# A change to a kernel

A Trainium2 kernel in raw Bass. Each change is traced through the code before it is run; then its result is given, and at the end why.

## The inputs

From the reference program:

~~~python
kernel_name = 'mk_hybrid_d2_jaxref_r8_10b596'
~~~

The reference program's inputs, by name, type and shape:

~~~text
L0_attn_a_x: float32 [1, 2048, 128]
L0_attn_a_W_in: float32 [3072, 128]
L0_attn_a_b_in: float32 [3072]
L0_attn_a_W_out: float32 [128, 1024]
L0_attn_a_b_out: float32 [128]
L0_attn_b_qkv_w: float32 [384, 128]
L0_attn_b_qkv_b: float32 [384]
L0_attn_b_kn_g: float32 [8]
L0_attn_b_kn_b: float32 [8]
L0_attn_b_vn_g: float32 [8]
L0_attn_b_vn_b: float32 [8]
L0_attn_b_temperature: float32 [16, 1, 1]
L0_attn_b_attn_bias: float32 [16, 8, 8]
L0_attn_b_p1_w: float32 [128, 128]
L0_attn_b_p1_b: float32 [128]
L0_attn_b_p2_w: float32 [128, 128]
L0_attn_b_p2_b: float32 [128]
L0_ffn_gate_w1: float32 [128, 128]
L0_ffn_gate_b1: float32 [128]
L0_ffn_gate_w2: float32 [8, 128]
L0_ffn_gate_b2: float32 [8]
L0_ffn_W1: float32 [512, 128]
L0_ffn_b1: float32 [512]
L0_ffn_W2: float32 [128, 512]
L0_ffn_b2: float32 [128]
L0_ffn_TW1: float32 [8, 512, 128]
L0_ffn_Tb1: float32 [8, 512]
L0_ffn_TW2: float32 [8, 128, 512]
L0_ffn_Tb2: float32 [8, 128]
L1_attn_a_Wq: float32 [128, 128]
L1_attn_a_bq: float32 [128]
L1_attn_a_Wk: float32 [128, 128]
L1_attn_a_bk: float32 [128]
L1_attn_a_Wv: float32 [128, 128]
L1_attn_a_bv: float32 [128]
L1_attn_a_Wo: float32 [128, 128]
L1_attn_a_bo: float32 [128]
L1_attn_b_ln_g: float32 [128]
L1_attn_b_ln_b: float32 [128]
L1_attn_b_qkv_w: float32 [384, 128]
L1_attn_b_qkv_b: float32 [384]
L1_attn_b_gate_w: float32 [128, 128]
L1_attn_b_gate_b: float32 [128]
L1_attn_b_proj_w: float32 [128, 128]
L1_attn_b_proj_b: float32 [128]
L1_ffn_W_r: float32 [128, 128]
L1_ffn_W_k: float32 [128, 128]
L1_ffn_W_v: float32 [128, 128]
L1_ffn_mu_r: float32 [128]
L1_ffn_mu_k: float32 [128]
~~~

## The kernel

This version passes the check below. Parts that the changes do not touch are left out, as marked.

~~~python
from contextlib import ExitStack
import numpy as np
import concourse.bass as bass
from concourse import mybir
ALU = mybir.AluOpType
ACT = mybir.ActivationFunctionType
AX_X = mybir.AxisListType.X
F32 = mybir.dt.float32
F32R = mybir.dt.float32r
BF16 = mybir.dt.bfloat16
P = 128
T = 2048
CW = 512
NC = T // CW
NT = T // P
EPS = 1e-5
HEADS = 16
# ... lines 18 to 20 left out
    def sb(self, name, shape, dt=F32):
        return self.stack.enter_context(self.nc.sbuf_tensor(f"{self.prefix}_{name}", shape, dt))
    def ps(self, name, shape, dt=F32):
        return self.stack.enter_context(self.nc.psum_tensor(f"{self.prefix}_{name}", shape, dt))
    def sem(self, name):
        return self.stack.enter_context(self.nc.semaphore(f"{self.prefix}_{name}"))
def chunk(c):
    return slice(c * CW, (c + 1) * CW)
def tile(t):
    return slice(t * P, (t + 1) * P)
class Norm:
    def __init__(self, scope):
        self.mean, self.centred, self.squared, self.var, self.std, self.diag, self.spread, self.out, self.recip = (
            scope.sem(n) for n in ("mean", "centred", "squared", "var", "std", "diag", "spread", "out", "recip"))
        self.runs = 0
def layernorm(nc, norm, const, x, out):
    b = NC * norm.runs
    norm.runs += 1
    with ExitStack() as stack:
        s = Scope(nc, stack, f"ln{norm.runs}")
        cen = s.sb("centred", [P, T])
        sq = s.sb("squared", [P, T])
        std = s.sb("std", [P, NC, 4])
        rstd = s.sb("rstd", [P, NC, 4])
        diag = s.sb("diag", [P, NC, 4, P])
        spread = s.ps("spread", [P, NC, CW])
        var = s.ps("var", [P, NC, CW])
        with nc.Block(no_gpsimd_drain=True) as block:
            @block.tensor
            def _(pe):
                def variances(c):
                    pe.wait_ge(norm.squared, b + c + 1)
                    for j in range(4):
                        last = nc.tensor.matmul(var[:, c, j:j + 1], sq[:, tile(4 * c + j)], const["mean"][:, 0:1],
                                                start=True, stop=True)
                    last.then_inc(norm.var, 1)
                def spread_out(c):
                    pe.wait_ge(norm.diag, b + c + 1)
                    nc.tensor.matmul(spread[:, c], const["ones"][:], diag[:, c].rearrange("p j q -> p (j q)"),
                                     start=True, stop=True).then_inc(norm.spread, 1)
                for c in range(NC):
                    nc.tensor.matmul(spread[:, c], const["mean"][:], x[:, chunk(c)],
                                     start=True, stop=True).then_inc(norm.mean, 1)
                variances(0)
                for c in range(1, NC):
                    variances(c)
                    spread_out(c - 1)
                spread_out(NC - 1)
            @block.scalar
            def _(act):
                def square(c):
                    act.wait_ge(norm.centred, b + c + 1)
                    nc.scalar.activation(sq[:, chunk(c)], cen[:, chunk(c)], ACT.Square).then_inc(norm.squared, 1)
                def root(c):
                    act.wait_ge(norm.var, b + c + 1)
                    nc.scalar.activation(std[:, c], var[:, c, 0:4], ACT.Sqrt, bias=const["eps"][:]).then_inc(norm.std, 1)
                square(0)
                for c in range(1, NC):
                    square(c)
                    root(c - 1)
                root(NC - 1)
            @block.vector
            def _(dve):
                def diagonal(c):
                    dve.wait_ge(norm.std, b + c + 1)
                    nc.vector.reciprocal(rstd[:, c], std[:, c]).then_inc(norm.recip, 1)
                    dve.wait_ge(norm.recip, b + c + 1)
                    nc.vector.tensor_tensor(diag[:, c], const["ident"][:, None, :].broadcast_to([P, 4, P]),
                                            rstd[:, c, :, None].broadcast_to([P, 4, P]),
                                            ALU.mult).then_inc(norm.diag, 1)
                def scale(c):
                    dve.wait_ge(norm.spread, b + c + 1)
                    dve.wait_ge(norm.centred, b + c + 1)
                    nc.vector.tensor_tensor(out[:, chunk(c)], spread[:, c], cen[:, chunk(c)],
                                            ALU.mult).then_inc(norm.out, 1)
                for c in range(NC):
                    dve.wait_ge(norm.mean, b + c + 1)
                    nc.vector.tensor_tensor(cen[:, chunk(c)], x[:, chunk(c)], spread[:, c],
                                            ALU.subtract).then_inc(norm.centred, 1)
                diagonal(0)
                for c in range(1, NC):
                    diagonal(c)
                    scale(c - 1)
# ... lines 104 to 110 stand in the diff
PAIR_COLS = 6 * P
def pair_schedule(following):
    ahead = {}
    def place(c, kts, items):
        for k, item in enumerate(items):
            ahead.setdefault((c, kts[k * len(kts) // len(items)]), []).append(item)
    place(0, range(0, 4), prepare(2))
    place(1, range(0, 4), maxima(2))
    place(1, [4], [TURN[2]])
    place(1, range(4, 8), prepare(3))
    place(2, range(0, 8), maxima(3))
    place(2, [8], [TURN[3]])
    if following:
        place(3, range(4, 8), prepare(0))
        place(3, range(8, 10), maxima(0))
        place(3, range(9, 11), prepare(1))
        place(3, [11], [TURN[0]])
        place(3, range(12, 16), maxima(1)[:8])
    plan = []
    for c in range(NC):
        keys = 4 * c + 4
        for kt in range(keys):
            plan.append(("score", "act", c, kt))
            if kt >= LAG:
                plan.append(("value", None, c, kt - LAG))
            elif c:
                plan.append(("value", None, c - 1, 4 * c + kt - LAG))
            if c and kt == DEN_STEP:
                plan.append(("den", "act", c - 1))
            if c and kt == OUT_STEP:
                plan.append(("out", "dve", c - 1))
            plan += ahead.get((c, kt), [])
    last = [TURN[1]] if following else []
    for item in [("value", None, NC - 1, NT - 2), ("value", None, NC - 1, NT - 1), ("den", "act", NC - 1),
                 ("out", "dve", NC - 1)]:
        plan += last[:2]
        last = last[2:]
        plan.append(item)
    return plan
def prepare(c):
# ... lines 151 to 157 stand in the diff
def added_to(c, kt):
    return (c, kt + 2) if c and kt < 2 else (c, kt)
def last_maximum(c):
    return maxima(c)[-1]
INCREMENTS = {
    "filled": lambda p: 1 if p[1] else 0,
    "dve_read": lambda p: 1 if p[1] == "dve" else 0,
    "act_read": lambda p: 1 if p[1] == "act" else 0,
# ... lines 166 to 172 stand in the diff
    "dve_added": lambda p: 1 if p[0] == "value" and p[3] % 2 == 1 and added_to(*p[2:]) == p[2:] else 0,
    "cleared": lambda p: 1 if p[0] == "value" and p[2:] == (0, 1) else 0,
    "rden_done": lambda p: 1 if p[0] == "den" else 0,
    "y_done": lambda p: 1 if p[0] == "den" else 0,
}
class Section:
    def __init__(self, plan, start, turn=None, i=0):
        self.plan, self.start, self.turn, self.i = plan, start, turn, i
        self.fills = [p for p in plan if p[1]]
        self.scores = [p for p in plan if p[0] == "score"]
    def within(self, i):
        return Section(self.plan, self.start, self.turn, i)
    def before(self, sem):
        return self.start[sem] + (self.i * self.turn[sem] if self.turn else 0)
    def after(self, sem, step, pos=None):
        at = self.plan.index(step) if step in self.plan else None
        if at is None or (pos is not None and at >= pos):
            return self.before(sem)
        return self.before(sem) + sum(INCREMENTS[sem](p) for p in self.plan[:at + 1])
def attention_a(nc, const, x, n, w_pairs, bias_pairs, value_bias, out_bias, trig):
    first_plan = prepare(0) + prepare(1) + maxima(0) + [TURN[0]] + maxima(1) + [TURN[1]]
    loop_plan = pair_schedule(True)
    last_plan = pair_schedule(False)
    per_turn = {sem: sum(inc(p) for p in loop_plan) for sem, inc in INCREMENTS.items()}
    at_loop = {sem: sum(inc(p) for p in first_plan) for sem, inc in INCREMENTS.items()}
    lead = Section(first_plan, {sem: 0 for sem in INCREMENTS})
    body = Section(loop_plan, at_loop, per_turn)
    tail = Section(last_plan, {sem: at_loop[sem] + (PAIRS - 1) * per_turn[sem] for sem in INCREMENTS})
    def run(eng, section_of):
        section_of(lead)
        with eng.Fori(0, PAIRS - 1) as i:
            section_of(body.within(i))
        section_of(tail)
    def first(c, kt):
        return max(0, kt - 4 * c) * P
    with ExitStack() as stack:
        s = Scope(nc, stack, "aa")
        w = s.sb("weights", [P, 5 * P])
        wo = s.sb("out_weights", [P, P])
        bias = s.sb("bias", [P, 4])
        vbias = s.sb("value_bias", [P, P])
        cos, sin = trig[:, 0], trig[:, 1]
        obias = s.sb("out_bias", [P, 1])
        t1 = s.sb("turned", [P, 2, CW])
        t2 = s.sb("straight", [P, 2, CW])
        y = s.sb("rotated", [P, 2, CW])
        q_hi = [s.sb(f"q_hi{h}", [P, T], F32R) for h in range(2)]
        q_lo = [s.sb(f"q_lo{h}", [KD + 1, T], F32R) for h in range(2)]
# ... lines 221 to 227 stand in the diff
        acc_p = s.sb("den_even", [P, 2, 2, CW])
        acc_d = s.sb("den_odd", [P, 2, 2, CW])
        zero = s.sb("zero", [P, 2])
        log_den = s.sb("log_den", [P, CW])
        rden = s.sb("rden", [P, CW])
        yv = s.sb("attended", [P, 2, CW])
        slot = s.ps("slot", [P, SLOTS, 2, CW])
        acc_y = s.ps("acc_y", [P, 2, CW])
        loaded = s.sem("weights_loaded")
        out_loaded = s.sem("out_weights_and_bias_loaded")
        filled = s.sem("slots_filled")
        dve_read = s.sem("slots_read_dve")
        act_read = s.sem("slots_read_act")
        turned = s.sem("rope_turned")
        rotated = s.sem("rope_rotated")
        hi_done = s.sem("hi_written")
        lo_done = s.sem("lo_written")
        max_done = s.sem("max_done")
        row_loaded = s.sem("max_rows_loaded")
        value_done = s.sem("value_products")
        pool_added = s.sem("added_even")
        dve_added = s.sem("added_odd")
        rden_done = s.sem("rden_done")
        y_done = s.sem("attended_done")
        prepared = s.sem("ones_and_zeros_prepared")
        cleared = s.sem("den_odd_cleared")
        x_biased = s.sem("x_biased")
        hi_rows = {0: slice(0, KD), 1: slice(KD, P)}
        def slot_of(sec, p):
            return slot[:, sec.fills.index(p) % SLOTS]
        def probs_of(sec, c, kt):
            return probs[:, sec.scores.index(("score", "act", c, kt)) % PROBS]
        with nc.Block(no_gpsimd_drain=True) as block:
            @block.sync
            def _(sp):
                def load(i):
                    sp.dma_start(w[:], w_pairs[:, bass.ts(i, PAIR_COLS)][:, 0:5 * P]).then_inc(loaded, 16)
                    sp.dma_start(bias[:], bias_pairs[:, bass.ts(i, 4)]).then_inc(loaded, 16)
                    sp.dma_start(vbias[:], value_bias[:, bass.ts(i, P)]).then_inc(loaded, 16)
                def load_out(i):
                    sp.dma_start(wo[:], w_pairs[:, bass.ts(i, PAIR_COLS)][:, 5 * P:]).then_inc(out_loaded, 16)
                load(0)
                sp.dma_start(obias[:], out_bias).then_inc(out_loaded, 16)
                load_out(0)
                def section(sec):
                    for p in sec.plan:
                        if p[0] == "turn":
                            c = p[2]
                            sp.wait_ge(act_read, sec.after("act_read", p))
                            for h in range(2):
                                dst = q_lo[h][KD:KD + 1, chunk(c)].rearrange("o (j q) -> o j q", j=4)
                                sp.dma_start(dst.bitcast(F32), rows[4 * h:4 * h + 4, c % 2, :].bitcast(F32))\
                                    .then_inc(row_loaded, 16)
                        elif p == ("v", "dve", NC - 1) and sec.turn:
                            sp.wait_ge(dve_read, sec.after("dve_read", p))
                            load(sec.i + 1)
                        elif p == ("out", "dve", NC - 1) and sec.turn:
                            sp.wait_ge(filled, sec.after("filled", p))
                            load_out(sec.i + 1)
                run(sp, section)
            @block.tensor
            def _(pe):
                pe.wait_ge(prepared, 3)
                def section(sec):
                    if sec is not lead:
                        pe.wait_ge(dve_read, sec.before("dve_read"))
                        pe.wait_ge(act_read, sec.before("act_read"))
                    for pos, p in enumerate(sec.plan):
                        kind = p[0]
                        if p[1]:
                            no = sec.fills.index(p)
                            if no >= SLOTS:
                                old = sec.fills[no - SLOTS]
                                if old[1] == "dve":
                                    pe.wait_ge(dve_read, sec.after("dve_read", old))
                                else:
                                    pe.wait_ge(act_read, sec.after("act_read", old))
                            sl = slot_of(sec, p)
                        if kind == "rope":
                            _, _, which, c = p
                            if c == 0 and which == 1:
                                pe.wait_ge(loaded, 48 if sec is lead else (sec.i + 2) * 48)
                            for b in range(2):
                                last = nc.tensor.matmul(sl[:, b], w[:, tile(2 * which + b)], n[:, chunk(c)],
                                                        start=True, stop=True)
                        elif kind == "v":
                            c = p[2]
                            for j in range(4):
# ... lines 316 to 333 stand in the diff
                            pe.wait_ge(max_done, sec.after("max_done", last_maximum(c), pos))
                            last = nc.tensor.transpose(sl[0:8, 0, 0:P], mx[:, c].rearrange("p h j -> p (h j)"),
                                                       const["ident"][:])
                        elif kind == "score":
                            _, _, c, kt = p
                            if kt == 0:
                                pe.wait_ge(row_loaded, sec.after("row_loaded", TURN[c], pos))
                                pe.wait_ge(lo_done, sec.after("lo_done", ("lo", None, 0, c), pos))
                            a = first(c, kt)
                            q0 = c * CW + a
                            m = CW - a
                            diagonal = kt >= 4 * c
                            for h in range(2):
                                nc.tensor.matmul(sl[:, h, a:], k_st[h][:, tile(kt)], q_hi[h][:, q0:q0 + m],
                                                 start=True, stop=False)
                                last = nc.tensor.matmul(sl[:, h, a:], k_one[h][:, tile(kt)], q_lo[h][:, q0:q0 + m],
                                                        start=False, stop=not diagonal)
                                if diagonal:
                                    last = nc.tensor.matmul(sl[:, h, a:a + P], const["ident_bf"][:],
                                                            const["mask_k"][:], start=False, stop=True)
                        elif kind == "value":
                            _, _, c, kt = p
                            pe.wait_ge(act_read, sec.after("act_read", ("score", "act", c, kt)))
                            if kt == 0:
                                pe.wait_ge(y_done, sec.after("y_done", ("den", "act", (c - 2) % NC), pos))
                            if kt == 4 * c:
                                pe.wait_ge(dve_read, sec.after("dve_read", ("v", "dve", c), pos))
                            a = first(c, kt)
                            for h in range(2):
                                last = nc.tensor.matmul(acc_y[KD * h:KD * h + KD, c % 2, a:],
                                                        v[:, kt, KD * h:KD * h + KD], probs_of(sec, c, kt)[:, h, a:],
                                                        start=(kt == 0), stop=(kt == 4 * c + 3))
                            last.then_inc(value_done, 1)
                        elif kind == "den":
                            c = p[2]
                            pe.wait_ge(pool_added, sec.after("pool_added", ("value", None, c, 4 * c + 2)))
                            pe.wait_ge(dve_added, sec.after("dve_added", ("value", None, c, 4 * c + 3)))
                            if c == 0:
                                pe.wait_ge(cleared, sec.after("cleared", ("value", None, 0, 1)))
                            for h in range(2):
                                o = sl[KD * h:KD * h + KD, 0]
                                nc.tensor.matmul(o, const["ones"][:, 0:KD], acc_p[:, c % 2, h], start=True, stop=False)
                                last = nc.tensor.matmul(o, const["ones"][:, 0:KD], acc_d[:, c % 2, h],
                                                        start=False, stop=True)
                        elif kind == "out":
                            c = p[2]
                            if c == 0:
                                pe.wait_ge(out_loaded, 16 + ((sec.i if sec.turn else PAIRS - 1) + 1) * 16)
                            pe.wait_ge(y_done, sec.after("y_done", ("den", "act", c)))
                            last = nc.tensor.matmul(sl[:, 0], wo[:], yv[:, c % 2], start=True, stop=True)
                        if p[1]:
                            last.then_inc(filled, 1)
                run(pe, section)
            @block.scalar
            def _(act):
                nc.scalar.preload_act_table_set("natural_log_exp_and_others")
                def section(sec):
                    for pos, p in enumerate(sec.plan):
                        if p[0] == "hi":
                            _, _, which, c = p
                            act.wait_ge(rotated, sec.after("rotated", ("rope", "dve", which, c)))
                            for h in range(2):
                                src = y[KD * h:KD * h + KD, which]
                                if which == 0:
                                    outs = (q_hi[h][0:KD, chunk(c)], q_hi[h][KD:P, chunk(c)])
                                else:
                                    outs = (k_st[h][hi_rows[h], chunk(c)], k_one[h][0:KD, chunk(c)])
                                for o in outs:
                                    nc.scalar.activation(o, src, ACT.Copy).then_inc(hi_done, 1)
                        if p[1] != "act":
                            continue
                        sl = slot_of(sec, p)
                        if p[0] == "turn":
                            c = p[2]
                            act.wait_ge(filled, sec.after("filled", p))
                            if sec is not lead:
                                act.wait_ge(row_loaded, sec.after("row_loaded", TURN[(c - 2) % NC], pos))
                            nc.scalar.activation(rows[:, c % 2], sl[0:8, 0, 0:P], ACT.Copy,
                                                 scale=-1.0).then_inc(act_read, 1)
                        elif p[0] == "den":
                            act.wait_ge(filled, sec.after("filled", p))
                            nc.scalar.activation(log_den[:], sl[:, 0], ACT.Ln).then_inc(act_read, 1)
# ... lines 416 to 418 left out
                        else:
# ... lines 420 to 433 left out
                            nc.scalar.activation(probs_of(sec, c, kt)[:, :, a:], sl[:, :, a:], ACT.Exp,
# ... lines 435 to 437 left out
            def _(pool):
                nc.gpsimd.memset(zero[:], 0.0).then_inc(prepared, 1)
                pool.wait_ge(prepared, 3)
                def section(sec):
                    adds, subtractions = sec.before("pool_added"), sec.before("lo_done")
                    for pos, p in enumerate(sec.plan):
# ... lines 444 to 451 left out
                            dst = acc_p[:, c % 2, :, a:]
                            if kt == 0 or (c and kt == 2):
                                pool.wait_ge(filled, sec.after("filled", ("den", "act", (c - 2) % NC), pos))
                            if kt == 0:
                                nc.gpsimd.tensor_tensor(dst, src, zero[:, :, None].broadcast_to([P, 2, CW]),
                                                        ALU.add).then_inc(pool_added, 1)
                            elif c and kt == 2:
                                nc.gpsimd.tensor_tensor(dst, probs_of(sec, c, 0), src,
                                                        ALU.add).then_inc(pool_added, 1)
                            else:
                                nc.gpsimd.tensor_tensor(dst, dst, src, ALU.add).then_inc(pool_added, 1)
                        elif p[0] == "lo":
                            _, _, which, c = p
                            pool.wait_ge(pool_added, adds)
                            for h in range(2):
                                pool.wait_ge(lo_done, subtractions)
                                subtractions = sec.after("lo_done", p) - 1 + h
                                pool.wait_ge(hi_done, sec.after("hi_done", ("hi", None, which, c)))
                                if which == 0:
                                    r = slice(KD * h, KD * h + KD)
                                    src_hi, o = q_hi[h][r, chunk(c)], q_lo[h][0:KD, chunk(c)]
                                else:
                                    src_hi, o = k_st[h][hi_rows[h], chunk(c)], k_st[h][hi_rows[1 - h], chunk(c)]
                                nc.gpsimd.tensor_tensor(o, y[KD * h:KD * h + KD, which], src_hi.bitcast(F32),
                                                        ALU.subtract).then_inc(lo_done, 1)
                run(pool, section)
            @block.vector
            def _(dve):
                for h in range(2):
                    nc.vector.memset(k_one[h][KD:KD + 1, :].bitcast(F32), 1.0).then_inc(prepared, 1)
                dve.wait_ge(out_loaded, 32)
                def section(sec):
                    def add(p, pos):
                        _, _, c, kt = p
                        dve.wait_ge(act_read, sec.after("act_read", ("score", "act", c, kt)))
                        dve.wait_ge(dve_added, sec.after("dve_added", p) - 1)
                        a = first(c, kt)
                        src = probs_of(sec, c, kt)[:, :, a:]
                        dst = acc_d[:, c % 2, :, a:]
                        if kt == 1:
                            nc.vector.memset(acc_d[:, c % 2, :, 0:a], 0.0).then_inc(cleared, 1)
                            nc.vector.tensor_copy(dst, src).then_inc(dve_added, 1)
                        elif kt == 3 and c:
                            dve.wait_ge(filled, sec.after("filled", ("den", "act", (c - 2) % NC), pos))
                            nc.vector.tensor_tensor(dst, probs_of(sec, c, 1), src, ALU.add).then_inc(dve_added, 1)
                        else:
                            nc.vector.tensor_tensor(dst, dst, src, ALU.add).then_inc(dve_added, 1)
                    for pos, p in enumerate(sec.plan):
                        kind = p[0]
                        if INCREMENTS["dve_added"](p):
                            add(p, pos)
                        if kind == "den":
                            c = p[2]
                            dve.wait_ge(rden_done, sec.after("rden_done", p))
                            dve.wait_ge(value_done, sec.after("value_done", ("value", None, c, 4 * c + 3)))
                            nc.vector.tensor_tensor(yv[:, c % 2], acc_y[:, c % 2], rden[:],
                                                    ALU.mult).then_inc(y_done, 1)
                        if p[1] != "dve":
                            continue
                        sl = slot_of(sec, p)
                        if kind == "rope":
                            _, _, which, c = p
                            if c == 0 and which == 1:
                                dve.wait_ge(loaded, 48 if sec is lead else (sec.i + 2) * 48)
                            dve.wait_ge(filled, sec.after("filled", p))
                            nc.vector.scalar_tensor_tensor(t1[:, which], sl[:, 1], bias[:, 2 * which + 1:2 * which + 2],
                                                           cos[:, chunk(c)], ALU.add, ALU.mult).then_inc(turned, 1)
                            nc.vector.scalar_tensor_tensor(t2[:, which], sl[:, 0], bias[:, 2 * which:2 * which + 1],
                                                           sin[:, chunk(c)], ALU.add, ALU.mult).then_inc(dve_read, 1)
                            dve.wait_ge(turned, sec.after("rotated", p))
                            dve.wait_ge(dve_read, sec.after("dve_read", p))
                            if not (sec is lead and c == 0):
                                dve.wait_ge(hi_done, sec.after("hi_done", ("hi", None, which, (c - 1) % NC), pos))
                                dve.wait_ge(lo_done, sec.after("lo_done", ("lo", None, which, (c - 1) % NC), pos))
                            nc.vector.tensor_tensor(y[:, which], t1[:, which], t2[:, which],
                                                    ALU.add).then_inc(rotated, 1)
                        elif kind == "v":
                            c = p[2]
                            dve.wait_ge(filled, sec.after("filled", p))
                            nc.vector.tensor_tensor(v[:, 4 * c:4 * c + 4], sl[:, 0].rearrange("p (t e) -> p t e", e=P),
# ... lines 532 to 548 stand in the diff
                            c = p[2]
                            dve.wait_ge(filled, sec.after("filled", p))
                            nc.vector.tensor_tensor(x[:, chunk(c)], sl[:, 0], x[:, chunk(c)],
                                                    ALU.add).then_inc(dve_read, 1)
                run(dve, section)
                dve.wait_ge(dve_read, tail.after("dve_read", ("out", "dve", NC - 1)))
                nc.vector.tensor_scalar(x[:], x[:], obias[:, 0:1], None, ALU.add).then_inc(x_biased, 1)
HD = P // HEADS
PARTS = 3
TERMS = [(0, 0), (0, 1), (1, 0), (0, 2), (2, 0), (1, 1)]
KROWS = len(TERMS) * HD
PAIRS_H = HEADS // 2
QUADS = HEADS // 4
GROUPS = NT * NC
def head_at(pos):
    return pos // 4 + 4 * (pos % 4)
def project_narrow(nc, n, wq, wk, wv, bq, bk, bv, q_stack, q_cleared, scratch, k_scratch, v_scratch):
    with ExitStack() as stack:
        s = Scope(nc, stack, "ph")
        full = s.sb("full", [P, 2, T])
        rest = s.sb("rest", [P, 2, T])
        parts = s.sb("parts", [P, 2, PARTS, T], BF16)
        v_pad = s.sb("values_padded", [P, NT, HEADS, 32])
        acc = s.ps("acc", [P, 8, CW])
        v_cleared = s.sem("v_cleared")
        v_stored = s.sem("v_stored")
        projected = s.sem("projected")
        full_done = s.sem("full_done")
        hi_done = s.sem("hi_done")
        rest_done = s.sem("rest_done")
        mid_done = s.sem("mid_done")
        lo_done = s.sem("lo_done")
        v_read = s.sem("v_read")
        stored = [s.sem(f"part{j}_stored") for j in range(PARTS)]
        stacked = [s.sem(f"{name}_stacked") for name in ("q", "k")]
        items = [(w, c) for c in range(NC) for w in range(2)]
        def stack_rows(eng, w, j):
            eng.wait_ge(stored[j], 32)
            src = scratch[w, j].rearrange("(pair par d) x -> par d pair x", par=2, d=HD)
            for t, term in enumerate(TERMS):
                if term[w] == j:
                    for par in range(2):
                        r = slice(64 * par + HD * t, 64 * par + HD * t + HD)
                        dst = q_stack[r] if w == 0 else k_scratch[par][HD * t:HD * t + HD]
                        eng.dma_start(dst, src[par]).then_inc(stacked[w], 16)
        with nc.Block(no_gpsimd_drain=True) as block:
            @block.tensor
            def _(pe):
                for i, (w, c) in enumerate(items):
                    nc.tensor.matmul(acc[:, i], (wq, wk)[w], n[:, chunk(c)], start=True,
                                     stop=True).then_inc(projected, 1)
                for g in range(4):
                    pe.wait_ge(full_done, g + 1)
                    for j in range(4):
                        last = nc.tensor.matmul(acc[:, g, tile(j)], n[:, tile(4 * g + j)], wv, start=True, stop=True)
                    last.then_inc(projected, 1)
            @block.vector
            def _(dve):
                for i, (w, c) in enumerate(items):
                    dve.wait_ge(projected, i + 1)
                    nc.vector.tensor_scalar(full[:, w, chunk(c)], acc[:, i], (bq, bk)[w], None,
                                            ALU.add).then_inc(full_done, 1)
                for i, (w, c) in enumerate(items):
                    dve.wait_ge(full_done, i + 1)
                    dve.wait_ge(hi_done, i + 1)
                    nc.vector.tensor_tensor(rest[:, w, chunk(c)], full[:, w, chunk(c)], parts[:, w, 0, chunk(c)],
                                            ALU.subtract).then_inc(rest_done, 1)
                for i, (w, c) in enumerate(items):
                    dve.wait_ge(rest_done, i + 1)
                    dve.wait_ge(mid_done, i + 1)
                    nc.vector.tensor_tensor(parts[:, w, 2, chunk(c)], rest[:, w, chunk(c)], parts[:, w, 1, chunk(c)],
                                            ALU.subtract).then_inc(lo_done, 1)
                dve.wait_ge(v_cleared, 1)
                for g in range(4):
                    dve.wait_ge(projected, 8 + g + 1)
                    for r in range(QUADS):
                        src = acc[:, g].rearrange("p (t j r d) -> p t j r d", t=4, j=4, r=4)[:, :, :, r]
                        shift = bv.rearrange("p (j r d) -> p j r d", j=4, r=4)[:, None, :, r].broadcast_to([P, 4, 4, HD])
                        nc.vector.tensor_tensor(v_pad[:, 4 * g:4 * g + 4, 4 * r:4 * r + 4, HD * r:HD * r + HD], src, shift,
                                                ALU.add).then_inc(v_read, 1)
# ... lines 629 to 654 left out
def softmax_over_heads(nc, const, x, att, q_stack, k_scratch, v_scratch, w_out, b_out):
# ... lines 656 to 658 left out
    SLOTS = 3
# ... lines 660 to 672 left out
    with ExitStack() as stack:
# ... lines 674 to 677 left out
        mx = s.sb("maxima", [P, 2, CW], BF16)
        ex = s.sb("exps", [P, 2, HEADS, CW])
        part = s.sb("part_sums", [P, 8, CW])
# ... lines 681 to 705 left out
        with nc.Block(no_gpsimd_drain=True) as block:
# ... lines 707 to 738 left out
            def _(pe):
                def fill(kind, g, j):
# ... lines 741 to 747 left out
                    sl = slot[:, no % SLOTS]
                    maxima_first = kind == "E" and j % 2 == 0
                    def less_maxima():
                        for e in range(2):
                            last = nc.tensor.matmul(sl[:, e], const["neg_ident_bf"][:], mx[:, g % 2],
                                                    start=maxima_first, stop=not maxima_first)
                        return last
                    def scores():
                        for e in range(2):
                            h = head_at(first_of(j) + 4 * e)
                            rows = slice(64 * e, 64 * e + KROWS)
                            last = nc.tensor.matmul(sl[:, e], k_tile[rows, g % K_BUFS, h],
# ... lines 760 to 786 left out
                def sum_up(g):
# ... lines 788 to 791 left out
                    for i in range(4):
                        last = nc.tensor.matmul(total[:], const["ident"][:], part[:, i], start=(i == 0), stop=(i == 3))
# ... lines 794 to 865 left out
            def _(dve):
                nc.vector.memset(k_tile[:], 0.0).then_inc(cleared, 1)
                def maxima(g):
# ... lines 869 to 872 left out
                    for k, m in enumerate((8, 4, 2, 1)):
                        if k:
                            dve.wait_ge(tree, 4 * g + k)
                        o = r[:, 0:m] if m > 1 else mx[:, g % 2:g % 2 + 1]
                        nc.vector.tensor_tensor(o, r[:, 0:m], r[:, m:2 * m], ALU.max).then_inc(tree, 1)
                def add_heads(g):
# ... lines 879 to 881 left out
                    for half in range(2):
                        dve.wait_ge(read, number["E", g, HALF * half + HALF - 1] + 1)
                        nc.vector.tensor_tensor(part[:, 4 * half:4 * half + 4], ex[:, b, 8 * half:8 * half + 4],
                                                ex[:, b, 8 * half + 4:8 * half + 8], ALU.add).then_inc(added, 1)
                    dve.wait_ge(added, ADDS * g + 2)
                    nc.vector.tensor_tensor(part[:, 0:4], part[:, 0:4], part[:, 4:8], ALU.add).then_inc(added, 1)
# ... lines 888 to 907 left out
def modulated_ffn(nc, const, x, n, w, vec):
    with ExitStack() as stack:
        s = Scope(nc, stack, f"ff{const['ffn_runs']}")
        const["ffn_runs"] += 1
# ... lines 912 to 934 left out
        with nc.Block(no_gpsimd_drain=True) as block:
# ... lines 936 to 982 left out
            def _(dve):
                dve.wait_ge(summed, NC)
                nc.vector.tensor_reduce(rmean[:, 0:1], rsum[:], AX_X, ALU.add).then_inc(averaged, 1)
# ... lines 986 to 988 left out
                nc.vector.tensor_scalar(spread[:], const["ones"][:], rmean[:, 1:2], None, ALU.mult).then_inc(averaged, 1)
# ... lines 990 to 995 left out
                nc.vector.tensor_reduce(mb[:], tmp[:], AX_X, ALU.add).then_inc(mixed_b, 1)
# ... lines 997 to 1015 left out
        self.runs = 0
def mix_ffn(nc, mix, const, x, n, w, mu):
# ... lines 1018 to 1022 left out
        old = s.sb("before", [P, 2, T])
# ... lines 1024 to 1076 left out
def channel_attention(nc, const, x, n, w, vec):
    with ExitStack() as stack:
# ... lines 1079 to 1111 left out
        with nc.Block(no_gpsimd_drain=True) as block:
# ... lines 1113 to 1143 left out
            def _(act):
                for half in range(2):
# ... lines 1146 to 1149 left out
                    nc.scalar.activation(std[:, t], var[:, t], ACT.Sqrt, bias=const["eps"][:],
# ... lines 1151 to 1155 left out
            def _(dve):
# ... lines 1157 to 1169 left out
                for half in range(2):
                    t = slice(HALF * half, HALF * half + HALF)
                    b = STEPS * half
                    nc.vector.tensor_reduce(mean[:, t], kv[:, t], AX_X, ALU.add).then_inc(step, 1)
# ... lines 1174 to 1178 left out
                    nc.vector.tensor_reduce(var[:, t], sq[:, t], AX_X, ALU.add).then_inc(step, 1)
# ... lines 1180 to 1207 left out
def gated_projections(nc, const, n, xn, w, vec, q, k, v_ext):
    with ExitStack() as stack:
# ... lines 1210 to 1235 left out
        with nc.Block(no_gpsimd_drain=True) as block:
            @block.tensor
            def _(pe):
                for c in range(NC):
                    nc.tensor.matmul(ps[:, c], w["gate"], n[:, chunk(c)], start=True, stop=True).then_inc(gate_ps, 1)
                for c in range(NC):
                    pe.wait_ge(gated, c + 1)
                    nc.tensor.matmul(ps[:, c], const["mean"][:], gate[:, chunk(c)], start=True, stop=True).then_inc(mean_ps, 1)
# ... lines 1244 to 1294 left out
def linear_attention(nc, const, x, q, k, v_ext, w, vec):
    with ExitStack() as stack:
# ... lines 1297 to 1336 left out
        with nc.Block(no_gpsimd_drain=True) as block:
# ... lines 1338 to 1355 left out
            def _(pe):
                pe.wait_ge(cleared, 1)
                def emit(step, base):
                    if has(step, base, 1):
# ... lines 1360 to 1369 left out
                        nc.tensor.transpose(kt_ps[:, 0:P], k_tile[:, b], const["ident"][:]).then_inc(turned, 1)
# ... lines 1371 to 1390 left out
                nc.tensor.matmul(st_ps[:, 0:2 * P], const["zero_bf"], const["zero_bf2"], start=True, stop=False,
# ... lines 1392 to 1397 left out
            def _(act):
                def emit(step, base):
                    if has(step, base, 0):
# ... lines 1401 to 1403 left out
                        nc.scalar.activation(nd[:, 1, bass.ts(t, P)], nd_ps[:, b, tile(1)], ACT.Identity,
                                             bias=const["eps"][:]).then_inc(nd_out, 1)
# ... lines 1406 to 1413 left out
            def _(dve):
# ... lines 1415 to 1422 left out
                def emit(step, base):
                    if has(step, base, 2):
                        spread_q(base + step + 2, step % 2)
                    if has(step, base, 1):
# ... lines 1427 to 1430 left out
                        nc.vector.tensor_tensor(prod[:, b], qk[:].rearrange("p g (h q) -> p (g h) q", h=4),
                                                const["causal"][:, None, :].broadcast_to([P, HEADS, P]),
# ... lines 1433 to 1453 left out
        self.tiles = {k: scope.sb(f"w_{k}", list(dram[k].shape), dram[k].dtype) for k in names}
# ... lines 1455 to 1466 left out
CONST_NAMES = ("mean", "ones", "ident", "eps", "causal", "ident_bf", "neg_ident_bf", "mask_q", "mask_k", "zeros_bf")
def build(nc, dram, out):
# ... lines 1469 to 1471 left out
    with ExitStack() as stack:
# ... lines 1473 to 1481 left out
        consts = Loads(nc, s, dram, CONST_NAMES, "const")
# ... lines 1483 to 1571 left out
def shape_constants():
# ... lines 1573 to 1582 left out
    return {
        "mean": np.full((P, P), 1.0 / P, f), "ones": np.ones((P, P), f), "ident": np.eye(P, dtype=f),
        "eps": np.full((P, 1), EPS, f), "causal": np.triu(np.ones((P, P), f)),
        "ident_bf": np.eye(P).astype(b), "neg_ident_bf": (-np.eye(P)).astype(b),
        "mask_q": np.triu(np.full((P, P), masked), 1).astype(b), "mask_k": np.tril(np.full((P, P), masked), -1).astype(b),
# ... lines 1588 to 1592 left out
def lay_out(a):
# ... lines 1594 to 1601 left out
    swap = np.arange(hw).reshape(HEADS, 2, KD // 2)[:, ::-1].reshape(-1)
    pairs, biases = [], []
    for p in range(PAIRS):
        r = slice(P * p, P * p + P)
        qk = [(w[o:o + hw][i], b[o:o + hw][i]) for o in (0, hw) for i in (np.arange(hw)[r], swap[r])]
# ... lines 1607 to 1651 left out
~~~

## The check

Each version is built for the chip and then run in the instruction-level simulator with its race detector on. The run must end, and the outputs must be finite and agree with the reference within bounds. A version can fail by a data race, a semaphore race, a deadlock, NaN or inf, wrong values, a read of memory that it has not written, or a refusal by the build. The simulator fills memory that was never written with NaN and refuses most reads of bytes that still belong to an earlier tile.

## Change 1, to the kernel above

~~~diff
--- before.py
+++ after.py
@@ -104,7 +104,6 @@
                 scale(NC - 1)
 KD = 64
 PAIRS = HEADS * KD // P
-MAX_W = 2 * CW
 SLOTS = 3
 PROBS = 5
 LAG = 2
@@ -151,7 +150,7 @@
     return [("rope", "dve", 1, c), ("rope", "dve", 0, c), ("v", "dve", c), ("hi", None, 1, c), ("hi", None, 0, c),
             ("lo", None, 1, c), ("lo", None, 0, c)]
 def maxima(c):
-    return [("max", "dve", h, qt, g) for qt in range(4 * c, 4 * c + 4) for h in range(2) for g in range(qt // 8 + 1)]
+    return [("max", "dve", qt, g) for qt in range(4 * c, 4 * c + 4) for g in range(c + 1)]
 DEN_STEP = LAG
 OUT_STEP = LAG + 1
 TURN = [("turn", "act", c) for c in range(NC)]
@@ -166,7 +165,7 @@
     "rotated": lambda p: 1 if p[0] == "rope" else 0,
     "hi_done": lambda p: 4 if p[0] == "hi" else 0,
     "lo_done": lambda p: 2 if p[0] == "lo" else 0,
-    "max_done": lambda p: 1 if p[0] == "max" and p == last_maximum(p[3] // 4) else 0,
+    "max_done": lambda p: 1 if p[0] == "max" and p == last_maximum(p[2] // 4) else 0,
     "row_loaded": lambda p: 32 if p[0] == "turn" else 0,
     "value_done": lambda p: 1 if p[0] == "value" else 0,
     "pool_added": lambda p: 1 if p[0] == "value" and p[3] % 2 == 0 and added_to(*p[2:]) == p[2:] else 0,
@@ -221,7 +220,7 @@
         k_st = [s.sb(f"k_stack{h}", [P, T], F32R) for h in range(2)]
         k_one = [s.sb(f"k_one{h}", [KD + 1, T], F32R) for h in range(2)]
         v = s.sb("values", [P, NT, P])
-        part = s.sb("part_max", [P, NC, 2, 4, 2])
+        part = s.sb("part_max", [P, NC, 2, 4, NC])
         mx = s.sb("maxima", [P, NC, 2, 4])
         rows = s.sb("max_rows", [8, 2, P], F32R)
         probs = s.sb("probs", [P, PROBS, 2, CW])
@@ -316,18 +315,18 @@
                                 last = nc.tensor.matmul(sl[:, 0, tile(j)], n[:, tile(4 * c + j)],
                                                         w[:, tile(4)], start=True, stop=True)
                         elif kind == "max":
-                            _, _, h, qt, g = p
+                            _, _, qt, g = p
                             if p == maxima(qt // 4)[0]:
                                 pe.wait_ge(hi_done, sec.after("hi_done", ("hi", None, 0, qt // 4), pos))
-                            keys = min(MAX_W, (qt + 1) * P - g * MAX_W)
-                            for b in range((keys + CW - 1) // CW):
-                                m = min(CW, keys - b * CW)
-                                k0 = g * MAX_W + b * CW
-                                diagonal = k0 + m == (qt + 1) * P
-                                last = nc.tensor.matmul(sl[:, b, 0:m], q_hi[h][hi_rows[h], tile(qt)], k_st[h][hi_rows[h], k0:k0 + m],
-                                                        start=True, stop=not diagonal)
-                                if diagonal:
-                                    last = nc.tensor.matmul(sl[:, b, m - P:m], const["ident_bf"][:],
+                            k0 = g * CW
+                            m = min(CW, (qt + 1) * P - k0)
+                            diagonal = k0 + m == (qt + 1) * P
+                            for h in range(2):
+                                last = nc.tensor.matmul(sl[:, h, 0:m], q_hi[h][hi_rows[h], tile(qt)],
+                                                        k_st[h][hi_rows[h], k0:k0 + m], start=True, stop=not diagonal)
+                            if diagonal:
+                                for h in range(2):
+                                    last = nc.tensor.matmul(sl[:, h, m - P:m], const["ident_bf"][:],
                                                             const["mask_q"][:], start=False, stop=True)
                         elif kind == "turn":
                             c = p[2]
@@ -532,17 +531,17 @@
                                                     vbias[:, None, :].broadcast_to([P, 4, P]),
                                                     ALU.add).then_inc(dve_read, 1)
                         elif kind == "max":
-                            _, _, h, qt, g = p
+                            _, _, qt, g = p
                             c, j = qt // 4, qt % 4
-                            keys = min(MAX_W, (qt + 1) * P - g * MAX_W)
+                            keys = min(CW, (qt + 1) * P - g * CW)
                             dve.wait_ge(filled, sec.after("filled", p))
-                            o = part[:, c, h, j, g:g + 1] if c >= 2 else mx[:, c, h, j:j + 1]
-                            nc.vector.tensor_reduce(o, sl.rearrange("p b m -> p (b m)")[:, 0:keys], AX_X,
-                                                    ALU.max).then_inc(dve_read, 1)
+                            o = part[:, c, :, j, g:g + 1] if c else mx[:, c, :, j:j + 1]
+                            nc.vector.tensor_reduce(o, sl[:, :, 0:keys], AX_X, ALU.max).then_inc(dve_read, 1)
                             if p == last_maximum(c):
                                 dve.wait_ge(dve_read, sec.after("dve_read", p))
-                                if c >= 2:
-                                    nc.vector.tensor_reduce(mx[:, c], part[:, c], AX_X, ALU.max).then_inc(max_done, 1)
+                                if c:
+                                    nc.vector.tensor_reduce(mx[:, c], part[:, c, :, :, 0:c + 1], AX_X,
+                                                            ALU.max).then_inc(max_done, 1)
                                 else:
                                     dve.sem_inc(max_done, 1)
                         elif kind == "out":
~~~

### Trace

1. Hunks in order.
 - `MAX_W` is deleted.
 - `maxima(c)` items become `("max", "dve", qt, g)`, with `g` in `range(c + 1)` and both heads in one item.
 - `max_done` tests `p[2] // 4`.
 - `part` becomes `[P, NC, 2, 4, NC]`.
 - The PE branch fills `sl[:, h, 0:m]` for h = 0, 1, then adds the mask to each.
 - The DVE branch reduces `sl[:, :, 0:keys]` into two outputs. The final reduce runs for c = 1, 2, 3 over `0:c + 1`.

2. Item counts. `maxima(c)` has 4(c+1) items: 4, 8, 12, 16, where it was 8, 8, 16, 16. Does `maxima(1)[:8]` drop items? It has exactly 8, so nothing is lost.
 - `maxima(0)`: 4 items over steps 8 and 9, two each.
 - `maxima(2)`: 12 over steps 0 to 3 of c=1, three each.
 - `maxima(3)`: 16 over steps 0 to 7 of c=2, two each.
 - Each TURN comes later: TURN[0] at (3,11), TURN[2] at (1,4), TURN[3] at (2,8), and TURN[1] in `last`.
 The placement keeps each turn after its maxima.

3. Tuple fields. The new tuple is (kind, engine, qt, g), so `p[2]` is qt. `last_maximum(c)` is ("max","dve",4c+3,c) and 4c+3 over 4 is c, so each chunk contributes one `max_done`. The lead gives 2 and each loop turn gives 4. The DVE does one increment per chunk: `sem_inc` for c=0, `then_inc` on the final reduce otherwise. PE waits for `sec.after("max_done", last_maximum(c), pos)`. For c=2 in the first trip that is 2+1 = 3, reached by the third increment. Other lambdas index `p[3]` only for "value". Could `fills.index(p)` confuse two items? Each (qt, g) is unique within a section, since `maxima(c)` occurs once per plan.

4. Key ranges. Take c=0, qt=0, g=0: k0=0, m=128, diagonal, mask on 0:128. For c=1, qt=5: g=0 gives m=512, and k0+m=512 differs from 768; g=1 gives k0=512, m=256, diagonal, mask on 128:256. For c=3, qt=15: g=0, 1, 2 have m=512 with ends at 512, 1024, 1536; g=3 has m=512, end 2048, diagonal. For g<c, an end equal to (qt+1)·128 would need qt = 4g+3, below 4c, so no false diagonal exists. Each key of the causal range is covered once, the mask falls on the same block as before, and the DVE's `min(CW, (qt + 1) * P - g * CW)` equals m.

5. PSUM banks. `slot` is [P, 3, 2, 512] fp32: each `sl[:, h]` is 2 KiB, one bank; six banks plus two for `acc_y` make eight. Does interleaving the heads clear an open group? The order is h0 start, h1 start, mask h0, mask h1. The Trainium skill's PSUM page limits a `first_mm` clear to the bank holding the output, and the heads have separate banks, so the mask on h0 still finds its bits set and adds. The heads use partitions 0:64 and 64:128, different row tiles, but into different banks, so two row tiles never meet in one bank. `last` ends as the h1 matmul or h1 mask; the TensorE page says matmuls complete in program order, so one `filled` increment covers both banks.

6. Slot reuse. The c=0 maxima now write bank 1 of the slot too, which they did not before. PE waits for the old fill's `dve_read` or `act_read`. After a rope fill, bank 1 is read first into `t1` and bank 0 second with the `dve_read` increment. Is the bank 1 read finished? VectorE is strict FIFO, and its page says the next op does not start until the pipe empties. In the unchanged lead, a rope for c=1 (fill 3) overwrites both banks of fill 0, also a rope, through this same wait. Closed by the FIFO. Across sections, PE waits for the whole `sec.before("dve_read")` and `act_read`.

7. The reduce. Input [P, 2, keys], at most two banks in one read; the advanced page allows one instruction to read several PSUM banks. Output `part[:, c, :, j, g:g+1]` is [P, 2, 1]: two results for two rows of X, fp32 in SBUF, legal for VectorE. The old call gave [P, 1] for [P, keys], the same kept-axis form one dimension smaller. The final reduce takes [P, 2, 4, c+1] to [P, 2, 4], three free dims with strides 16, 4, 1, and the old one had the same rank.

8. Is any unwritten column of `part` read? For c=1 the read is g 0:2, and qt 4 to 7 each write g=0 and g=1 for both h. For c=3 all four are written. For c=0, `mx[:, 0, :, j:j+1]` receives j = 0 to 3 directly. RAW: the final reduce follows `dve.wait_ge(dve_read, sec.after("dve_read", p))`, counting every reduce up to p. No uninitialised column remains.

9. WAR on `mx` and `part` in the next trip. A rewrite of `mx[:, c]` follows a `filled` wait for a later max fill; PE issued the transpose reading `mx[:, c]` earlier and completes in order. That transpose had waited on `max_done`, so the earlier read of `part` is finished as well. For c=1, which newly uses `part`, TURN[1] precedes the next `maxima(1)`, so the chain holds.

10. Operand readiness. PE waits `hi_done` at `maxima(qt // 4)[0]`, for ("hi", 0, c), which follows ("hi", 1, c) in `prepare(c)`; smaller chunks count earlier. For `maxima(1)` at (3,12), `prepare(1)` sits at steps 9 and 10. The `lo` writes to `k_st` go to `hi_rows[1 - h]`, rows the maxima do not read. Next-pair rewrites of chunk 0 start at (3,4), after the maxima of c=3 in PE order.

11. Deadlock: apart from `prepared` and the weight loads, PE waits only on fills three back and plan-earlier results; DVE waits on plan-earlier or current fills. Plan order orders all of these, so no cycle arises among them.

12. Space: `part` grows from 64 to 128 fp32, 256 bytes per partition. Left-out lines might name `MAX_W`; the printed uses were all replaced.

13. Weighing. No fault was found. The riskiest new access is the two-bank reduce of `sl[:, :, 0:keys]` into a strided [P, 2, 1] output, closed by the `filled` wait on the in-order last matmul and by its shape count. The forecast is that the version should pass, with a small remainder for builder shape checks.

Verdict before the run: it passes the check (chance of passing: 88 in 100).

### Result

The version passed the check. It also gave the right result on a Trainium2 chip.

## Why change 1 passed

A near version failed with a data race:

~~~text
PsumBankConflict: PSUM bank conflict (core 0): PE WRITE(aa_slot) and the earlier PE WRITE(aa_slot) both use PSUM bank 0, partitions 0-31, and nothing orders them: the earlier instruction is PE instruction #43 and engine PE is only synchronized with PE instructions through #34. PSUM collision: two Tensor Engine matmuls from different row tiles (stationary operands at SBUF partitions 0 and 64, tiling mode 64x128) write the same PSUM bank quadrant (partitions 0-127 and 0-127) without ordering. The PE array runs different row tiles of one tiling mode concurrently; on trn2 this is NRT error 1004 (PSUM_COLLISION) at 4 or more fp32 columns per matmul and silently wrong sums at 1-2 columns.
[cut]
~~~

From that version to this one:

~~~diff
--- before.py
+++ after.py
@@ -326,9 +326,7 @@
                                                         k_st[h][hi_rows[h], k0:k0 + m], start=True, stop=not diagonal)
                             if diagonal:
-                                for swap in range(2):
-                                    for h in range(2):
-                                        r = hi_rows[h ^ swap]
-                                        last = nc.tensor.matmul(sl[:, h, m - P:m], const["ident_bf"][r],
-                                                                const["mask_q"][r], start=False, stop=swap == 1)
+                                for h in range(2):
+                                    last = nc.tensor.matmul(sl[:, h, m - P:m], const["ident_bf"][:],
+                                                            const["mask_q"][:], start=False, stop=True)
                         elif kind == "turn":
                             c = p[2]
~~~

The easiest place to break was the diagonal mask, a second group of matmuls into banks that 64-row matmuls have just written. The scores for head h use `q_hi[h][hi_rows[h], tile(qt)]`, so bank `sl[:, 0]` is written from SBUF partitions 0 to 63 and `sl[:, 1]` from 64 to 127.

The passing line adds the mask with `const["ident_bf"][:]` and `const["mask_q"][:]`, all 128 rows. That matmul is not one of two 64-row tiles of one tiling mode.

The near version split the mask with `r = hi_rows[h ^ swap]`. At `swap` 1, head 0's bank receives a matmul whose stationary operand starts at partition 64, after matmuls into the same bank from partition 0. The message reports this: stationary operands at 0 and 64, mode 64x128, bank 0, the earlier write being PE #43 while PE is synchronised with its own instructions only through #34. It does not name the source lines; as #43 is the earlier write, it is likely a head 0 matmul from partition 0, and the later write the `swap` 1 matmul of head 0.

The deciding rule is in the message, and the Trainium skill's PSUM page, which quotes AWS's tiling guide, agrees: different row tiles may not write one bank at the same time, and software must order them. Program order on the PE queue was not enough.

The trace in hindsight. The forecast was right. Step 5 decided it: it separated the two heads' row tiles by bank and kept each open group's bits apart. No step's conclusion is false. Step 6 cites the VectorE page short: that page adds that a next op that is not held starts earlier, so the empty pipe is not a general rule. Step 5 left a gap: it says "two row tiles never meet in one bank" from the heads' score matmuls alone, and does not examine the mask matmul's row span, which is what the near version changed. Step 13 ranked the two-bank reduce as riskiest instead. The pass settles its doubt about builder shape checks and step 12's about a remaining use of `MAX_W`. Recounted and correct: items 4, 8, 12, 16; `max_done` 2 in the lead and 4 a turn; `part` growth of 256 bytes.

To carry over. When a change regroups matmuls into shared PSUM banks, list the start partition and row span of every stationary operand that writes each bank: two 64-row tiles of one tiling mode at partitions 0 and 64 that write the same bank quadrant need ordering beyond the PE queue, and separate banks or a full 128-row operand avoid the pair.
